# A change to a kernel

A Trainium2 kernel in raw Bass. Each change is traced through the code before it is run; then its result is given, and at the end why.

## The inputs

From the reference program:

~~~python
kernel_name = 'mk_xattn_ffn_d1_seqx_r4_77f853'
~~~

The reference program's inputs, by name, type and shape:

~~~text
x: float32 [8, 256, 256]
ctx_1024: float32 [8, 256, 256]
mask_BxS2_ik1: int32 [8, 256]
L0_ffn_w1_w: float32 [1024, 256]
L0_ffn_w1_s: float32 [1024]
L0_ffn_w2_w: float32 [1024, 256]
L0_ffn_w2_s: float32 [1024]
L0_ffn_h1_w: float32 [1024, 1024]
L0_ffn_h1_s: float32 [1024]
L0_ffn_h2_w: float32 [1024, 1024]
L0_ffn_h2_s: float32 [1024]
L0_ffn_w3_w: float32 [256, 1024]
L0_ffn_w3_s: float32 [256]
~~~

## The kernel

This version passes the check below. Parts that the changes do not touch are left out, as marked.

~~~python
from contextlib import ExitStack
import concourse.bass as bass
from concourse import mybir
F32 = mybir.dt.float32
F32R = mybir.dt.float32r
BF16 = mybir.dt.bfloat16
I32 = mybir.dt.int32
U16 = mybir.dt.uint16
ALU = mybir.AluOpType
ACT = mybir.ActivationFunctionType
AXIS = mybir.AxisListType
P = 128
BATCH, SEQ, EMB, HID = 8, 256, 256, 1024
PAIR = 2
TOK = PAIR * SEQ
TILES = BATCH // PAIR
ROWS = TOK // P
EC = EMB // P
HC = HID // P
# ... lines 20 to 27 stand in the diff
DOWN_P = HC * EMB // PIECE
# ... lines 29 to 39 stand in the diff
    ctx_v = ctx_rows_d.rearrange("(t r p) d -> t p r d", p=P, r=ROWS)
    out_v = out.rearrange("(t r p) d -> t p r d", p=P, r=ROWS)
    stack = ExitStack()
    with stack:
        def sb(name, shape, dt=F32):
            return stack.enter_context(nc.sbuf_tensor(name, shape, dt))
        def sem(name):
            return stack.enter_context(nc.semaphore(name))
        weights = sb("weights", [P, PIECES, PIECE], F32R)
        h_hi = [sb(f"h_hi{n}", [P, HC, TOK], F32R) for n in range(2)]
        h_lo = [sb(f"h_lo{n}", [P, HC, TOK], F32R) for n in range(2)]
        xn_hi = sb("xn_hi", [P, EC, TOK], F32R)
        xn_lo = sb("xn_lo", [P, EC, TOK], F32R)
        x_in = sb("x_in", [P, ROWS, EMB])
        x_attn = sb("x_attn", [P, ROWS, EMB])
        residual = sb("residual", [P, ROWS, EMB])
        ctx_rows = sb("ctx_rows", [P, ROWS, EMB])
        ctx_cols = sb("ctx_cols", [P, EC, TOK])
        mask = sb("mask", [P, PAIR, KEYS])
        work = sb("work", [P, ROWS * EMB])
        turned = sb("turned", [P, EC * TOK])
        gate = sb("gate", [P, 2, TOK])
        act32 = sb("act32", [P, 3, TOK])
# ... lines 63 to 69 stand in the diff
        flag_out = sb("flag_out", [P, 2])
        ones = sb("ones", [P, P])
        stats = sb("stats", [P, ROWS, 6])
        mean_var = sb("mean_var", [P, ROWS, 2])
        var_eps = sb("var_eps", [P, ROWS])
        rstd = sb("rstd", [P, ROWS])
        minus_half = sb("minus_half", [P, ROWS])
        row_max = sb("row_max", [P, ROWS])
        neg_max = sb("neg_max", [P, ROWS])
        row_sum = sb("row_sum", [P, ROWS])
        zero_col = sb("zero_col", [P, 1])
        table_out = sb("table_out", [P, 2])
        inv_sum = sb("inv_sum", [P, ROWS])
        xn = work[:].rearrange("p (r d) -> p r d", r=ROWS)
# ... lines 84 to 93 stand in the diff
        down_scale_in = sem("down_scale_in")
        x_loaded = [sem(f"x_loaded{b}") for b in range(PAIR)]
        ctx_cols_in = sem("ctx_cols_in")
        ctx_rows_in = sem("ctx_rows_in")
        mask_loaded = sem("mask_loaded")
        out_stored = sem("out_stored")
        ident_made = sem("ident_made")
        idle_made = sem("idle_made")
        tri_made = sem("tri_made")
        pool_step = sem("pool_step")
        rstd_ready = sem("rstd_ready")
        ones_made = sem("ones_made")
        flag_mm = sem("flag_mm")
        flag_ready = sem("flag_ready")
        low_summed = sem("low_summed")
        q_evacuated = sem("q_evacuated")
        probs_ready = sem("probs_ready")
        xn_hi_ready = sem("xn_hi_ready")
# ... lines 112 to 115 left out
        stats_step = sem("stats_step")
        moments = sem("moments")
        xn_ready = sem("xn_ready")
        maxed = sem("maxed")
        mask_step = sem("mask_step")
        mask_made = sem("mask_made")
        neg_ready = sem("neg_ready")
        inv_ready = sem("inv_ready")
        probs_evac = [sem(f"probs_evac{b}") for b in range(PAIR)]
        x_attn_done = sem("x_attn_done")
        xn_split = sem("xn_split")
# ... lines 127 to 131 left out
        q_turned = sem("q_turned")
        scores_done = sem("scores_done")
        probs_turned = sem("probs_turned")
# ... lines 135 to 150 stand in the diff
        @block.sync
        def _(sp):
            def load_queries(t):
                for b in range(PAIR):
                    rows = slice(2 * b, 2 * b + 2)
                    sp.dma_start(x_in[:, rows], x_v[t][:, rows]).then_inc(x_loaded[b], 16)
# ... lines 157 to 163 stand in the diff
                sp.wait_ge(x_attn_done, ROWS * t)
                load_queries(t)
# ... lines 166 to 168 left out
            def stage(n):
                sp.dma_start(staged_d[n], weights_d[n]).then_inc(staged[n], 16)
            def load_piece(n):
                sp.wait_ge(staged[n], 16)
                sp.dma_start(weights[:, n].bitcast(F32), staged_d[n]).then_inc(loaded[n], 16)
            def store(t):
# ... lines 175 to 189 stand in the diff
            for n in range(2, PIECES):
# ... lines 191 to 196 stand in the diff
                    sp.wait_ge(x_attn_done, ROWS)
                    load_queries(1)
                if n == FLAG_PIECES[HID1C][1] - 1:
# ... lines 200 to 205 stand in the diff
            for t in range(TILES - 2, TILES):
                store(t)
            sp.wait_ge(out_stored, 16 * ROWS * TILES)
        @block.gpsimd
        def _(pool):
            steps = [0]
            def chain(ins):
                ins.then_inc(pool_step, 1)
                steps[0] += 1
                pool.wait_ge(pool_step, steps[0])
# ... lines 216 to 264 stand in the diff
            def set_residual(t):
                act.wait_ge(x_attn_done, ROWS * (t + 1))
                if not isinstance(t, int) or t > 0:
                    act.wait_ge(out_stored, 16 * ROWS * t)
                nc.scalar.activation(residual[:], x_attn[:], ACT.Copy).then_inc(residual_set, 1)
            def hi_part(t, c):
                act.wait_ge(gated, HC * t + c + 1)
                nc.scalar.activation(h_hi[0][:, c], act32[:, c % 3], ACT.Copy).then_inc(hi_done, 1)
            def first_layer(t, tests=()):
# ... lines 274 to 279 stand in the diff
                                             scale=gate_scale[:, c:c + 1]).then_inc(gate_done, 1)
                    if c >= 1:
# ... lines 282 to 307 left out
                    load_table(1, ACT.Silu)
            def load_table(n, function):
# ... lines 310 to 327 stand in the diff
            after = ((0, 0), (0, 0), (0, 1), (0, 1), (0, 2), (0, 3), (0, 4), (0, 5), (0, 6), (0, 7),
                     (1, 0), (1, 0), (1, 1), (1, 1), (1, 2))
# ... lines 330 to 336 left out
        def _(dve):
# ... lines 338 to 385 stand in the diff
                                                   op0=ALU.mult, op1=ALU.add).then_inc(x_attn_done, 1)
            def stats_after_attention(t, b):
# ... lines 388 to 405 stand in the diff
                                        ).then_inc(flag_ready, 1)
            def first_layer(t):
                for c in range(HC + 1):
                    if t == 0 and c == 6:
                        take_flag(HID1A)
                    if c < HC:
                        dve.wait_ge(up_mm, HC * t + c + 1)
# ... lines 413 to 415 left out
                        nc.vector.scalar_tensor_tensor(out=act32[:, c % 3], in0=ring[(2 * c + 1) % RING][:],
# ... lines 417 to 423 stand in the diff
            def split_hidden(t, layer, c):
# ... lines 425 to 427 left out
                nc.vector.tensor_copy(h_hi[buf][:, c], act32[:, n % 3]).then_inc(hi_made, 1)
# ... lines 429 to 443 left out
            def tile(t, more=True):
                first_layer(t)
                for layer in range(2):
                    for c in range(HC):
# ... lines 448 to 459 left out
                        if at == (0, 0):
                            for r in range(ROWS):
                                if r % 2 == 0:
                                    dve.wait_ge(x_loaded[r // 2], 16 * (t + 2))
                                norm_stats(r, x_in)
                        if at in ((0, 1), (1, HID2_CHUNKS[2][0])):
                            for r in range(ROWS):
                                norm_moments(r)
# ... lines 468 to 475 stand in the diff
                        if at == (1, HID2_CHUNKS[0][1] - 1):
# ... lines 477 to 485 left out
                if more:
                    for b in range(PAIR):
                        split_xn(t + 1, b)
# ... lines 489 to 518 stand in the diff
                tile(t)
            tile(TILES - 1, more=False)
        @block.tensor
        def _(pe):
# ... lines 523 to 529 stand in the diff
                    ins.then_inc(done, 1)
# ... lines 531 to 537 stand in the diff
                            ins = nc.tensor.matmul(att[b][:, cols], q_cols[:, b, c, q * P:(q + 1) * P],
                                                   ctx_cols[:, c, b * SEQ:b * SEQ + (q + 1) * P],
# ... lines 540 to 546 stand in the diff
                ins.then_inc(probs_turned, 1)
# ... lines 548 to 554 stand in the diff
                        ins = nc.tensor.matmul(att[b][:, q * EMB:(q + 1) * EMB],
# ... lines 556 to 569 stand in the diff
                    for which, done in ((0, gate_mm), (1, up_mm)):
# ... lines 571 to 577 stand in the diff
                                                       stop=(k == EC - 1 and part is xn_lo))
                        if toks.stop == TOK:
                            ins.then_inc(done, 1)
# ... lines 581 to 599 left out
            def down(t, dt):
                last = HC - 1
                for r, chunks in ((0, range(last)), (1, range(last)), (0, (last,)), (1, (last,)),
# ... lines 603 to 606 left out
                    for k in chunks:
# ... lines 608 to 611 left out
                        for part in (h_hi[0], h_lo[0]):
                            ins = nc.tensor.matmul(bank[:, 0:EMB], part[:, k, r * P:(r + 1) * P].bitcast(dt), w,
                                                   start=(k == 0 and part is h_hi[0]),
                                                   stop=(k == last and part is h_lo[0]))
                    if chunks[-1] == last:
# ... lines 617 to 622 stand in the diff
                with pe.Else():
                    products(F32)
            def sum_flag(flag):
                first, end = FLAG_PIECES[flag]
                pe.wait_ge(low_summed, end)
# ... lines 628 to 642 stand in the diff
                hid1(HID1B, 3)
                sum_flag(HID1C)
                hid1(HID1B, 4)
# ... lines 646 to 665 stand in the diff
                for b in range(PAIR):
                    attend(1, b)
# ... lines 668 to 670 left out
            def tile(t, more=True):
# ... lines 672 to 691 left out
                if more:
                    turn_rows(t + 1, 1, xn_turned)
                segment(LAST, lambda dt: down(t, dt))
# ... lines 695 to 716 stand in the diff
            tile(TILES - 1, more=False)
def kernel(**inputs):
# ... lines 719 to 726 left out
    key_mask = np.asarray(inputs["mask_BxS2_ik1"])
    gate_up = np.stack([chunked(inputs["L0_ffn_w1_w"], HC), chunked(inputs["L0_ffn_w2_w"], HC)], axis=2)
    gate_up = gate_up.reshape(GU_P, 2, P, PIECE // 2).transpose(0, 2, 1, 3).reshape(GU_P, P, PIECE)
    hidden = [chunked(inputs[f"L0_ffn_h{n}_w"], HC).reshape(H_P, P, PIECE) for n in (1, 2)]
    down = chunked(inputs["L0_ffn_w3_w"], 1).reshape(P, DOWN_P, PIECE).transpose(1, 0, 2)
    scales = np.stack([np.asarray(inputs[f"L0_ffn_{n}_s"]).reshape(HC, P).T for n in ("w1", "w2", "h1", "h2")], axis=1)
    arrays = {
# ... lines 734 to 740 stand in the diff
    }
# ... lines 742 to 748 left out
~~~

## The check

Each version is built for the chip and then run in the instruction-level simulator with its race detector on. The run must end, and the outputs must be finite and agree with the reference within bounds. A version can fail by a data race, a semaphore race, a deadlock, NaN or inf, wrong values, a read of memory that it has not written, or a refusal by the build. The simulator fills memory that was never written with NaN and refuses most reads of bytes that still belong to an earlier tile. The race detector takes semaphore waits and drains, with what follows from them, as order. Queue order serves between TensorE's matmuls and transposes, except in the row-tile case below; on another engine it does not order a compute instruction's write after an earlier compute instruction's read, whatever the distance. It also counts as data races, when nothing orders them, two engines on one PSUM bank and 32-partition quadrant, reads included; two matmuls from different row tiles of one tiling mode into one bank and quadrant; and two Pool instructions in which different Q7 cores both read or both write the same 16 partitions, the cores being counted from each operand's start partition. A wait on an engine's compute instruction covers its earlier compute instructions. Most reads of SBUF or PSUM bytes last written under another tensor's name are refused, padding included.

## Change 1, to the kernel above

~~~diff
--- before.py
+++ after.py
@@ -20,8 +20,8 @@
 KEYS = P + SEQ
 EPS = 1e-5
 SCALE = float(EMB) ** -0.5
-MASKED = -1.5e38
-FLOOR = -1.0e37
+MASKED = -5.0e35
+FLOOR = -1.0e35
 PIECE = 1024
 GU_P = 2 * EC * HID // PIECE
 H_P = HC * HID // PIECE
@@ -29,11 +29,12 @@
 PIECES = GU_P + 2 * H_P + DOWN_P
 HID1_CHUNKS = ((0, 3), (3, 5), (5, 8))
 HID2_CHUNKS = ((0, 3), (3, 5), (5, 8))
-GATE_UP_A, GATE_UP_B, HID1A, HID1B, HID1C, HID2A, HID2B, LAST = range(8)
-FLAG_ENDS = (2, 4, 7, 9, 12, 15, 17, PIECES)
+GATE_UP_A, GATE_UP_B, GATE_UP_C, HID1A, HID1B, HID1C, HID2A, HID2B, LAST = range(9)
+FLAG_ENDS = (1, 2, 4, 7, 9, 12, 15, 17, PIECES)
 FLAG_PIECES = tuple(zip((0, *FLAG_ENDS), FLAG_ENDS))
 RING = 6
 CH = 3 * HC
+FIRST_ROWS = (1, 0, 3, 2)
 def xattn_ffn(nc, x, ctx_rows_d, ctx_cols_d, mask_d, weights_d, scales_d, down_scale_d, out):
     staged_d = nc.dram_tensor("weights_staged", [PIECES, P, PIECE], F32).ap()
     x_v = x.rearrange("(t r p) d -> t p r d", p=P, r=ROWS)
@@ -63,7 +64,7 @@
         down_scale = sb("down_scale", [P, EMB])
         scales = sb("scales", [P, 4, HC])
         ident = sb("ident", [P, P])
-        tri = sb("tri", [P, P])
+        tri = sb("tri", [P, PAIR, P])
         scaled = sb("scaled", [P, 2, EMB])
         low_sums = sb("low_sums", [P, PIECES])
         seg_flags = sb("seg_flags", [P, len(FLAG_PIECES)])
@@ -84,10 +85,14 @@
         probs = work[:, 0:PAIR * KEYS].rearrange("p (b k) -> p b k", b=PAIR)
         q_cols = turned[:].rearrange("p (b c t) -> p b c t", b=PAIR, c=EC)
         test_out = scaled[:].rearrange("p n d -> p (n d)").bitcast(BF16)
+        xn_first = act32[:, 0:2].rearrange("p n (r d) -> p (n r) d", d=EMB)
+        first_pieces = [h_hi[1][:, 2 * n:2 * n + 2].rearrange("p c t -> p (c t)") for n in range(2)]
+        raw_pieces = [gate[:].rearrange("p n t -> p (n t)"), residual[:].rearrange("p r d -> p (r d)")]
         probs_t = turned[:, 0:PAIR * KEYS].rearrange("p (b k) -> p b k", b=PAIR)
         gate_scale, up_scale, h1_scale, h2_scale = (scales[:, n] for n in range(4))
         att = [stack.enter_context(nc.psum_tensor(f"att{n}", [P, 512], F32)) for n in range(2)]
         ring = [stack.enter_context(nc.psum_tensor(f"ring{n}", [P, 512], F32)) for n in range(RING)]
+        first_bank = [ring[0], ring[1], att[0], att[1]]
         staged = [sem(f"staged{n}") for n in range(PIECES)]
         loaded = [sem(f"loaded{n}") for n in range(PIECES)]
         scales_in = sem("scales_in")
@@ -135,16 +140,37 @@
         attended = sem("attended")
         xn_turned = sem("xn_turned")
         gate_mm = sem("gate_mm")
+        raw_in = [sem(f"raw_in{n}") for n in range(2)]
+        first_copied = sem("first_copied")
+        first_stats = sem("first_stats")
+        first_moments = sem("first_moments")
+        first_rstd = sem("first_rstd")
+        first_dev = [sem(f"first_dev{r}") for r in range(ROWS)]
+        first_turned = sem("first_turned")
+        first_q = [sem(f"first_q{r}") for r in range(ROWS)]
+        first_scores = [sem(f"first_scores{r}") for r in range(ROWS)]
+        first_maxed = sem("first_maxed")
+        first_neg = [sem(f"first_neg{r}") for r in range(ROWS)]
+        first_probs = [sem(f"first_probs{r}") for r in range(ROWS)]
+        first_probs_turned = [sem(f"first_probs_turned{r}") for r in range(ROWS)]
+        first_probs_t = [sem(f"first_probs_t{r}") for r in range(ROWS)]
+        first_inv = sem("first_inv")
+        first_attended = [sem(f"first_attended{r}") for r in range(ROWS)]
+        first_xn = [sem(f"first_xn{r}") for r in range(ROWS)]
+        first_xn_turned = [sem(f"first_xn_turned{r}") for r in range(ROWS)]
+        first_xn_hi = [sem(f"first_xn_hi{r}") for r in range(ROWS)]
         up_mm = sem("up_mm")
         hid_mm = sem("hid_mm")
         down_mm = sem("down_mm")
         def flag_bank(flag):
             first, end = FLAG_PIECES[flag]
-            if flag == GATE_UP_A:
-                return ring[4][:, 0:end - first]
+            if flag in (GATE_UP_A, GATE_UP_B):
+                return ring[4][:, 8 * flag:8 * flag + end - first]
             if flag <= HID1C:
                 return att[0][:, 0:end - first]
             return att[1][:, KEYS:KEYS + end - first]
+        def probs_cols(r):
+            return slice(0, P) if r % 2 == 0 else slice(P, KEYS)
         def key_cols(q):
             return slice(0, P) if q == 0 else slice(P, KEYS)
         block = stack.enter_context(nc.Block())
@@ -157,7 +183,7 @@
             def load_keys(t):
                 sp.dma_start(ctx_cols[:], ctx_cols_d[t]).then_inc(ctx_cols_in, 16)
             def load_mask(t):
-                sp.dma_start(mask[:].bitcast(I32), mask_d[t].partition_broadcast(P)).then_inc(mask_loaded, 16)
+                sp.dma_start(mask[:, :, P:KEYS].bitcast(I32), mask_d[t].partition_broadcast(P)).then_inc(mask_loaded, 16)
             def load_values(t):
                 sp.dma_start(ctx_rows[:], ctx_v[t]).then_inc(ctx_rows_in, 16)
             def load_next(t):
@@ -175,15 +201,15 @@
                 for r in range(ROWS):
                     sp.wait_ge(result_done, ROWS * t + r + 1)
                     sp.dma_start(out_v[t][:, r], residual[:, r]).then_inc(out_stored, 16)
+            def load_raw(n):
+                sp.dma_start(raw_pieces[n], weights_d[n]).then_inc(raw_in[n], 16)
             load_queries(0)
+            load_mask(0)
             load_keys(0)
-            stage(0)
-            load_mask(0)
-            stage(1)
-            load_piece(0)
+            load_raw(0)
             load_values(0)
+            load_raw(1)
             stage(2)
-            load_piece(1)
             sp.dma_start(scales[:], scales_d).then_inc(scales_in, 16)
             stage(3)
             ahead = 2
@@ -191,6 +217,8 @@
                 load_piece(n)
                 if n + ahead < PIECES:
                     stage(n + ahead)
+                if n in (FLAG_PIECES[HID1C][0], FLAG_PIECES[HID1C][0] + 1):
+                    stage(n - FLAG_PIECES[HID1C][0])
                 if n == FLAG_PIECES[HID1A][0]:
                     sp.dma_start(down_scale[:], down_scale_d.partition_broadcast(P)).then_inc(down_scale_in, 16)
                 if n == FLAG_PIECES[HID1B][0]:
@@ -200,6 +228,8 @@
                     load_keys(1)
                     load_mask(1)
                     load_values(1)
+            for n in range(2):
+                load_piece(n)
             for t in range(TILES - 2):
                 load_next(t + 2)
                 store(t)
@@ -216,49 +246,92 @@
             chain(nc.gpsimd.memset(ident[:], 0.0))
             nc.gpsimd.affine_select(out=ident[:], in_=ident[:], compare_op=ALU.not_equal, fill=1.0, base=0,
                                     pattern=[[-1, P]], channel_multiplier=1).then_inc(ident_made, 1)
-            nc.gpsimd.memset(minus_half[:], -0.5).then_inc(ident_made, 1)
+            chain(nc.gpsimd.memset(minus_half[:], -0.5))
             chain(nc.gpsimd.memset(tri[:], 0.0))
-            nc.gpsimd.affine_select(out=tri[:], in_=tri[:], compare_op=ALU.is_ge, fill=MASKED, base=0,
-                                    pattern=[[-1, P]], channel_multiplier=1).then_inc(tri_made, 1)
+            chain(nc.gpsimd.affine_select(out=tri[:], in_=tri[:], compare_op=ALU.is_ge, fill=MASKED, base=0,
+                                          pattern=[[0, PAIR], [-1, P]], channel_multiplier=1))
             nc.gpsimd.memset(ones[:], 1.0).then_inc(ones_made, 1)
-            pool.wait_ge(ident_made, 2)
-            def make_rstd(t, norm, rows=range(ROWS)):
-                pool.wait_ge(moments, ROWS * (2 * t + norm) + rows[-1] + 1)
-                cols = slice(rows[0], rows[-1] + 1)
+            def make_mask(t):
+                pool.wait_ge(mask_loaded, 16 * (t + 1))
+                chain(nc.gpsimd.tensor_scalar(mask[:, :, P:KEYS], mask[:, :, P:KEYS].bitcast(I32), 0.0, MASKED,
+                                              ALU.is_equal, ALU.mult))
+                nc.gpsimd.tensor_tensor(mask[:, :, 2 * P:KEYS], mask[:, :, 2 * P:KEYS], tri[:], op=ALU.add
+                                        ).then_inc(mask_made, 1)
+                nc.gpsimd.tensor_tensor(mask[:, :, 0:P], mask[:, :, P:2 * P], tri[:], op=ALU.add
+                                        ).then_inc(mask_made, 1)
+            def rstd_of(cols):
                 chain(nc.gpsimd.tensor_scalar(var_eps[:, cols], mean_var[:, cols, 1], 1.0, EPS, ALU.mult, ALU.add))
-                nc.gpsimd.tensor_tensor(rstd[:, cols], var_eps[:, cols], minus_half[:, cols], op=ALU.pow
-                                        ).then_inc(rstd_ready, len(rows))
-            make_rstd(0, 0, range(0, 2))
-            make_rstd(0, 0, range(2, ROWS))
-            make_rstd(0, 1, range(0, 2))
-            make_rstd(0, 1, range(2, ROWS))
+                return nc.gpsimd.tensor_tensor(rstd[:, cols], var_eps[:, cols], minus_half[:, cols], op=ALU.pow)
+            def make_rstd(t, norm):
+                pool.wait_ge(moments, ROWS * (2 * (t - 1) + norm + 1))
+                rstd_of(slice(0, ROWS)).then_inc(rstd_ready, 1)
+            def first_rstd_of(rows, count):
+                pool.wait_ge(first_moments, count)
+                rstd_of(slice(min(rows), max(rows) + 1)).then_inc(first_rstd, len(rows))
+            def first_weights(n):
+                pool.wait_ge(raw_in[n], 16)
+                nc.gpsimd.tensor_copy(first_pieces[n], raw_pieces[n]).then_inc(first_copied, 1)
+            make_mask(0)
+            first_rstd_of((0, 1), 2)
+            first_rstd_of((2, 3), 4)
+            first_weights(0)
+            first_rstd_of((1,), 5)
+            first_rstd_of((0,), 6)
+            first_weights(1)
+            first_rstd_of((2, 3), 8)
             for t in range(1, TILES):
                 make_rstd(t, 0)
+                make_mask(t)
                 make_rstd(t, 1)
         @block.scalar
         def _(act):
-            def test_piece(n):
-                act.wait_ge(loaded[n], 16)
+            def test_piece(n, piece=None, landed=None):
+                act.wait_ge(landed or loaded[n], 16)
                 if n:
                     act.wait_ge(low_summed, n)
-                low = weights[:, n].bitcast(U16)[:, 0:2 * PIECE:2]
+                low = (weights[:, n] if piece is None else piece).bitcast(U16)[:, 0:2 * PIECE:2]
                 nc.scalar.activation(test_out, low, ACT.Copy, accum_out=low_sums[:, n:n + 1]
                                      ).then_inc(low_summed, 1)
             def evacuate_q(t):
                 for b in range(PAIR):
-                    act.wait_ge(q_turned, PAIR * t + b + 1)
-                    nc.scalar.activation(turned[:, b * 512:(b + 1) * 512], att[b][:], ACT.Copy, scale=SCALE
+                    act.wait_ge(q_turned, PAIR * (t - 1) + b + 1)
+                    nc.scalar.activation(turned[:, b * 512:(b + 1) * 512], att[b][:], ACT.Copy, scale=-SCALE
                                          ).then_inc(q_evacuated, 1)
+            def first_deviation(r, count):
+                act.wait_ge(first_moments, count)
+                nc.scalar.activation(xn[:, r], x_in[:, r], ACT.Identity, bias=mean_var[:, r, 0:1], scale=-1.0
+                                     ).then_inc(first_dev[r], 1)
+            def first_queries(r):
+                act.wait_ge(first_turned, FIRST_ROWS.index(r) + 1)
+                b, q = divmod(r, 2)
+                nc.scalar.activation(q_cols[:, b, :, q * P:(q + 1) * P],
+                                     first_bank[r][:, 0:EMB].rearrange("p (c t) -> p c t", c=EC), ACT.Copy,
+                                     scale=-SCALE).then_inc(first_q[r], 1)
+            def first_exponentials(r):
+                act.wait_ge(first_neg[r], 1)
+                cols = probs[:, r // 2, probs_cols(r)]
+                nc.scalar.activation(cols, cols, ACT.Exp, bias=neg_max[:, r:r + 1], scale=rstd[:, r:r + 1],
+                                     accum_out=row_sum[:, r:r + 1]).then_inc(first_probs[r], 1)
+            def first_evacuate_probs(r):
+                act.wait_ge(first_probs_turned[r], 1)
+                cols = probs_cols(r)
+                nc.scalar.activation(probs_t[:, r // 2, cols], first_bank[r][:, cols], ACT.Copy
+                                     ).then_inc(first_probs_t[r], 1)
+            def first_split(r):
+                act.wait_ge(first_xn_turned[r], 1)
+                nc.scalar.activation(xn_hi[:, :, r * P:(r + 1) * P],
+                                     first_bank[r][:, 0:EMB].rearrange("p (c t) -> p c t", c=EC), ACT.Copy
+                                     ).then_inc(first_xn_hi[r], 1)
             def exponentials(t):
                 for n in range(ROWS):
                     b, cols = n // 2, key_cols(n % 2)
                     if n % 2 == 0:
-                        act.wait_ge(neg_ready, PAIR * t + b + 1)
+                        act.wait_ge(neg_ready, PAIR * (t - 1) + b + 1)
                     nc.scalar.activation(probs[:, b, cols], probs[:, b, cols], ACT.Exp, bias=neg_max[:, n:n + 1],
-                                         accum_out=row_sum[:, n:n + 1]).then_inc(probs_ready, 1)
+                                         scale=rstd[:, n:n + 1], accum_out=row_sum[:, n:n + 1]).then_inc(probs_ready, 1)
             def split_xn(t):
                 for b in range(PAIR):
-                    act.wait_ge(xn_turned, PAIR * t + b + 1)
+                    act.wait_ge(xn_turned, PAIR * (t - 1) + b + 1)
                     nc.scalar.activation(xn_hi[:, :, b * SEQ:(b + 1) * SEQ],
                                          att[b][:].rearrange("p (c t) -> p c t", c=EC), ACT.Copy
                                          ).then_inc(xn_hi_ready, 1)
@@ -274,6 +347,8 @@
                 for c in range(HC + 1):
                     if c < HC:
                         act.wait_ge(gate_mm, HC * t + c + 1)
+                        if t == 0 and c < 2:
+                            act.wait_ge(up_mm, c + 1)
                         if c >= 2 or not isinstance(t, int) or t > 0:
                             act.wait_ge(gated, HC * t + c - 1)
                         nc.scalar.activation(gate[:, c % 2], ring[2 * c % RING][:], ACT.Silu,
@@ -310,18 +385,26 @@
                 nc.scalar.activation(table_out[:, n:n + 1], zero_col[:], function)
             act.wait_ge(down_free, ROWS)
             load_table(0, ACT.Exp)
-            evacuate_q(0)
-            exponentials(0)
-            act.wait_ge(probs_turned, PAIR)
-            nc.scalar.activation(probs_t[:, 1], att[1][:, 0:KEYS], ACT.Copy).then_inc(probs_evac[1], 1)
+            first_deviation(1, 1)
+            first_queries(1)
+            first_queries(0)
+            first_deviation(3, 3)
+            first_deviation(2, 4)
+            first_exponentials(1)
+            first_exponentials(0)
+            first_evacuate_probs(0)
+            test_piece(0, raw_pieces[0], raw_in[0])
+            first_exponentials(3)
+            first_evacuate_probs(3)
+            test_piece(1, raw_pieces[1], raw_in[1])
+            first_exponentials(2)
+            first_split(1)
+            first_evacuate_probs(2)
+            first_split(0)
             load_table(1, ACT.Silu)
-            for n in range(*FLAG_PIECES[GATE_UP_A]):
-                test_piece(n)
-            split_xn(0)
-            act.wait_ge(flag_mm, GATE_UP_A + 1)
-            nc.scalar.activation(flag_out[0:1], flag_bank(GATE_UP_A)[0:1], ACT.Copy,
-                                 accum_out=seg_flags[0:1, GATE_UP_A:GATE_UP_A + 1]).then_inc(flag_ready, 1)
-            for n in range(*FLAG_PIECES[GATE_UP_B]):
+            first_split(3)
+            first_split(2)
+            for n in range(*FLAG_PIECES[GATE_UP_C]):
                 test_piece(n)
             act.wait_ge(scales_in, 16)
             tests = {"first layer": list(range(*FLAG_PIECES[HID1A]))}
@@ -338,48 +421,42 @@
             def norm_stats(r, src):
                 nc.vector.bn_stats(out=stats[:, r], in_=src[:, r]).then_inc(stats_step, 1)
             def wait_stats(t, norm, r):
-                dve.wait_ge(stats_step, ROWS * (2 * t + norm) + r + 1)
+                dve.wait_ge(stats_step, ROWS * (2 * (t - 1) + norm) + r + 1)
             def norm_moments(r):
                 nc.vector.bn_aggr(out=mean_var[:, r], in_=stats[:, r]).then_inc(moments, 1)
             def normalise(t, norm, src, r):
-                if r % 2 == 0:
-                    dve.wait_ge(moments, ROWS * (2 * t + norm) + r + 2)
-                    dve.wait_ge(rstd_ready, ROWS * (2 * t + norm) + (r + 2 if isinstance(t, int) and t == 0 else ROWS))
-                nc.vector.tensor_scalar(xn[:, r], src[:, r], mean_var[:, r, 0:1], rstd[:, r:r + 1],
+                if r == 0:
+                    dve.wait_ge(moments, ROWS * (2 * (t - 1) + norm + 1))
+                    if norm:
+                        dve.wait_ge(rstd_ready, 2 * t)
+                factor = rstd[:, r:r + 1] if norm else -1.0
+                nc.vector.tensor_scalar(xn[:, r], src[:, r], mean_var[:, r, 0:1], factor,
                                         ALU.subtract, ALU.mult).then_inc(xn_ready, 1)
-            def make_mask(t):
-                dve.wait_ge(mask_loaded, 16 * (t + 1))
-                nc.vector.tensor_scalar(mask[:], mask[:].bitcast(I32), 0.0, MASKED, ALU.is_equal, ALU.mult
-                                        ).then_inc(mask_step, 1)
-                dve.wait_ge(mask_step, t + 1)
-                for b in range(PAIR):
-                    for at in (0, KEYS - P):
-                        ins = nc.vector.tensor_tensor(mask[:, b, at:at + P], mask[:, b, at:at + P], tri[:],
-                                                      op=ALU.add)
-                ins.then_inc(mask_made, 1)
             def wait_scores(t):
-                dve.wait_ge(mask_made, t + 1)
-                dve.wait_ge(scores_done, PAIR * (t + 1))
+                dve.wait_ge(mask_made, 2 * (t + 1))
+                dve.wait_ge(rstd_ready, 2 * t - 1)
+                dve.wait_ge(scores_done, PAIR * t)
             def mask_and_max(t, b):
                 for n in (2 * b, 2 * b + 1):
                     cols = key_cols(n % 2)
                     nc.vector.tensor_tensor_reduce(out=probs[:, b, cols], in0=att[b][:, cols], in1=mask[:, b, cols],
                                                    scale=1.0, scalar=FLOOR, op0=ALU.add, op1=ALU.max,
                                                    accum_out=row_max[:, n:n + 1]).then_inc(maxed, 1)
-                dve.wait_ge(maxed, ROWS * t + 2 * b + 2)
-                nc.vector.tensor_scalar(neg_max[:, 2 * b:2 * b + 2], row_max[:, 2 * b:2 * b + 2], -1.0, None, ALU.mult
-                                        ).then_inc(neg_ready, 1)
+                dve.wait_ge(maxed, ROWS * (t - 1) + 2 * b + 2)
+                cols = slice(2 * b, 2 * b + 2)
+                nc.vector.scalar_tensor_tensor(out=neg_max[:, cols], in0=row_max[:, cols], scalar=-1.0,
+                                               in1=rstd[:, cols], op0=ALU.mult, op1=ALU.mult).then_inc(neg_ready, 1)
             def evacuate_probs(t, b):
-                dve.wait_ge(probs_turned, PAIR * t + b + 1)
+                dve.wait_ge(probs_turned, PAIR * (t - 1) + b + 1)
                 nc.vector.tensor_copy(probs_t[:, b], att[b][:, 0:KEYS]).then_inc(probs_evac[b], 1)
             def add_attention(t, b):
                 if b == 0:
-                    dve.wait_ge(probs_ready, ROWS * (t + 1))
+                    dve.wait_ge(probs_ready, ROWS * t)
                     nc.vector.reciprocal(inv_sum[:], row_sum[:]).then_inc(inv_ready, 1)
-                    dve.wait_ge(inv_ready, t + 1)
-                if b == 0 and (not isinstance(t, int) or t > 0):
+                    dve.wait_ge(inv_ready, t)
+                if b == 0:
                     dve.wait_ge(residual_set, t)
-                dve.wait_ge(attended, PAIR * t + b + 1)
+                dve.wait_ge(attended, PAIR * (t - 1) + b + 1)
                 for r in (2 * b, 2 * b + 1):
                     nc.vector.scalar_tensor_tensor(out=x_attn[:, r], in0=att[b][:, (r % 2) * EMB:][:, 0:EMB],
                                                    scalar=inv_sum[:, r:r + 1], in1=x_in[:, r],
@@ -388,18 +465,64 @@
                 for r in (2 * b, 2 * b + 1):
                     dve.wait_ge(x_attn_done, ROWS * t + r + 1)
                     norm_stats(r, x_attn)
-            def moments_after_attention(t, b):
-                for r in (2 * b, 2 * b + 1):
-                    wait_stats(t, 1, r)
-                    norm_moments(r)
             def split_xn(t, b):
                 toks = slice(b * SEQ, (b + 1) * SEQ)
-                dve.wait_ge(xn_hi_ready, PAIR * t + b + 1)
+                dve.wait_ge(xn_hi_ready, PAIR * (t - 1) + b + 1)
                 nc.vector.tensor_tensor(xn_lo[:, :, toks], att[b][:].rearrange("p (c t) -> p c t", c=EC),
                                         xn_hi[:, :, toks].bitcast(F32), op=ALU.subtract).then_inc(xn_split, 1)
             def lo_part(t, n, buf, c):
                 nc.vector.tensor_tensor(h_lo[buf][:, c], act32[:, n % 3], h_hi[buf][:, c].bitcast(F32),
                                         op=ALU.subtract).then_inc(split, 1)
+            def first_moments_of(r, src, count):
+                nc.vector.bn_stats(out=stats[:, r], in_=src[:, r]).then_inc(first_stats, 1)
+                dve.wait_ge(first_stats, count)
+                nc.vector.bn_aggr(out=mean_var[:, r], in_=stats[:, r]).then_inc(first_moments, 1)
+            def first_deviation(r, count):
+                dve.wait_ge(first_moments, count)
+                nc.vector.tensor_scalar(xn[:, r], x_in[:, r], mean_var[:, r, 0:1], -1.0, ALU.subtract, ALU.mult
+                                        ).then_inc(first_dev[r], 1)
+            def first_queries(r):
+                dve.wait_ge(first_turned, FIRST_ROWS.index(r) + 1)
+                b, q = divmod(r, 2)
+                nc.vector.tensor_scalar(q_cols[:, b, :, q * P:(q + 1) * P],
+                                        first_bank[r][:, 0:EMB].rearrange("p (c t) -> p c t", c=EC), -SCALE, None,
+                                        ALU.mult).then_inc(first_q[r], 1)
+            def first_max(r):
+                dve.wait_ge(first_scores[r], 1)
+                nc.vector.tensor_tensor_reduce(out=probs[:, r // 2, probs_cols(r)],
+                                               in0=first_bank[r][:, 0:(r % 2 + 1) * P],
+                                               in1=mask[:, r // 2, probs_cols(r)], scale=1.0, scalar=FLOOR,
+                                               op0=ALU.add, op1=ALU.max, accum_out=row_max[:, r:r + 1]
+                                               ).then_inc(first_maxed, 1)
+                dve.wait_ge(first_maxed, FIRST_ROWS.index(r) + 1)
+                nc.vector.scalar_tensor_tensor(out=neg_max[:, r:r + 1], in0=row_max[:, r:r + 1], scalar=-1.0,
+                                               in1=rstd[:, r:r + 1], op0=ALU.mult, op1=ALU.mult
+                                               ).then_inc(first_neg[r], 1)
+            def first_evacuate_probs(r):
+                dve.wait_ge(first_probs_turned[r], 1)
+                cols = probs_cols(r)
+                nc.vector.tensor_copy(probs_t[:, r // 2, cols], first_bank[r][:, cols]).then_inc(first_probs_t[r], 1)
+            def first_inverse(rows, count):
+                for r in rows:
+                    dve.wait_ge(first_probs[r], 1)
+                cols = slice(min(rows), max(rows) + 1)
+                nc.vector.reciprocal(inv_sum[:, cols], row_sum[:, cols]).then_inc(first_inv, 1)
+                dve.wait_ge(first_inv, count)
+            def first_attention(r, count):
+                dve.wait_ge(first_attended[r], 1)
+                nc.vector.scalar_tensor_tensor(out=x_attn[:, r], in0=first_bank[r][:, 0:EMB], scalar=inv_sum[:, r:r + 1],
+                                               in1=x_in[:, r], op0=ALU.mult, op1=ALU.add).then_inc(x_attn_done, 1)
+                dve.wait_ge(x_attn_done, FIRST_ROWS.index(r) + 1)
+                first_moments_of(r, x_attn, count)
+            def first_normalise(r, count):
+                dve.wait_ge(first_rstd, count)
+                nc.vector.tensor_scalar(xn_first[:, r], x_attn[:, r], mean_var[:, r, 0:1], rstd[:, r:r + 1],
+                                        ALU.subtract, ALU.mult).then_inc(first_xn[r], 1)
+            def first_split(r):
+                dve.wait_ge(first_xn_hi[r], 1)
+                toks = slice(r * P, (r + 1) * P)
+                nc.vector.tensor_tensor(xn_lo[:, :, toks], first_bank[r][:, 0:EMB].rearrange("p (c t) -> p c t", c=EC),
+                                        xn_hi[:, :, toks].bitcast(F32), op=ALU.subtract).then_inc(xn_split, 1)
             def take_flag(flag):
                 dve.wait_ge(flag_mm, flag + 1)
                 nc.vector.tensor_reduce(seg_flags[0:1, flag:flag + 1], flag_bank(flag)[0:1], axis=AXIS.X, op=ALU.add
@@ -417,7 +540,7 @@
                                                        scalar=up_scale[:, c:c + 1], in1=gate[:, c % 2],
                                                        op0=ALU.mult, op1=ALU.mult).then_inc(gated, 1)
                     if t == 0 and c == 0:
-                        take_flag(GATE_UP_B)
+                        take_flag(GATE_UP_C)
                     if c >= 1:
                         dve.wait_ge(hi_done, HC * t + c)
                         lo_part(t, c - 1, 0, c - 1)
@@ -468,8 +591,6 @@
                         if at == (0, 2):
                             for r in range(ROWS):
                                 normalise(t + 1, 0, x_in, r)
-                        if at == (0, 4):
-                            make_mask(t + 1)
                         if at == (0, HC - 1):
                             for b in range(PAIR):
                                 mask_and_max(t + 1, b)
@@ -489,30 +610,39 @@
                 results(t)
             nc.vector.memset(zero_col[:], 0.0).then_inc(down_free, ROWS)
             nc.vector.memset(h_lo[0][:, 0].bitcast(F32), 0.0).then_inc(idle_made, 1)
-            for b in range(PAIR):
-                dve.wait_ge(x_loaded[b], 16)
-                for r in (2 * b, 2 * b + 1):
-                    norm_stats(r, x_in)
-                for r in (2 * b, 2 * b + 1):
-                    wait_stats(0, 0, r)
-                    norm_moments(r)
-            for r in range(ROWS):
-                normalise(0, 0, x_in, r)
-            dve.wait_ge(tri_made, 1)
-            make_mask(0)
-            dve.wait_ge(mask_made, 1)
-            for b in range(PAIR):
-                dve.wait_ge(scores_done, b + 1)
-                mask_and_max(0, b)
-            evacuate_probs(0, 0)
-            for b in range(PAIR):
-                add_attention(0, b)
-                stats_after_attention(0, b)
-                moments_after_attention(0, b)
-            for r in range(ROWS):
-                normalise(0, 1, x_attn, r)
-            for b in range(PAIR):
-                split_xn(0, b)
+            dve.wait_ge(x_loaded[0], 16)
+            first_moments_of(1, x_in, 1)
+            first_moments_of(0, x_in, 2)
+            first_deviation(0, 2)
+            dve.wait_ge(x_loaded[1], 16)
+            first_moments_of(3, x_in, 3)
+            first_moments_of(2, x_in, 4)
+            dve.wait_ge(mask_made, 2)
+            dve.wait_ge(first_rstd, 2)
+            first_max(1)
+            first_max(0)
+            first_queries(3)
+            first_queries(2)
+            first_evacuate_probs(1)
+            dve.wait_ge(first_rstd, 4)
+            first_max(3)
+            first_inverse((0, 1), 1)
+            first_attention(1, 5)
+            first_attention(0, 6)
+            first_max(2)
+            first_normalise(1, 5)
+            first_split(1)
+            first_normalise(0, 6)
+            first_inverse((2, 3), 2)
+            first_split(0)
+            take_flag(GATE_UP_A)
+            first_attention(3, 7)
+            first_attention(2, 8)
+            take_flag(GATE_UP_B)
+            for r in (3, 2):
+                first_normalise(r, 8)
+            for r in (3, 2):
+                first_split(r)
             dve.wait_ge(scales_in, 16)
             tile(0)
             for t in range(1, TILES - 1):
@@ -523,7 +653,7 @@
             def turn_rows(t, norm, done):
                 for b in range(PAIR):
                     for r in (2 * b, 2 * b + 1):
-                        pe.wait_ge(xn_ready, ROWS * (2 * t + norm) + r + 1)
+                        pe.wait_ge(xn_ready, ROWS * (2 * (t - 1) + norm) + r + 1)
                         for c in range(EC):
                             at = c * SEQ + r % 2 * P
                             ins = nc.tensor.transpose(att[b][:, at:at + P], xn[:, r, c * P:(c + 1) * P], ident[:])
@@ -531,7 +661,7 @@
             def scores(t):
                 pe.wait_ge(ctx_cols_in, 16 * (t + 1))
                 for b in range(PAIR):
-                    pe.wait_ge(q_evacuated, PAIR * t + b + 1)
+                    pe.wait_ge(q_evacuated, PAIR * (t - 1) + b + 1)
                     for q in range(2):
                         cols = key_cols(q)
                         for c in range(EC):
@@ -540,7 +670,7 @@
                                                    start=(c == 0), stop=(c == EC - 1))
                     ins.then_inc(scores_done, 1)
             def turn_probs(t, b):
-                pe.wait_ge(probs_ready, ROWS * t + 2 * b + 2)
+                pe.wait_ge(probs_ready, ROWS * (t - 1) + 2 * b + 2)
                 for n in range(KEYS // P):
                     ins = nc.tensor.transpose(att[b][:, n * P:(n + 1) * P], probs[:, b, n * P:(n + 1) * P],
                                               ident[:])
@@ -548,7 +678,7 @@
             def attend(t, b):
                 if b == 0:
                     pe.wait_ge(ctx_rows_in, 16 * (t + 1))
-                pe.wait_ge(probs_evac[b], t + 1)
+                pe.wait_ge(probs_evac[b], t)
                 for q in range(2):
                     for k in range(q + 1):
                         n = k + q
@@ -556,14 +686,20 @@
                                                probs_t[:, b, n * P:(n + 1) * P], ctx_rows[:, 2 * b + k],
                                                start=(k == 0), stop=(k == q))
                 ins.then_inc(attended, 1)
-            def gate_and_up(t, chunks, dt):
-                ahead = [c for c in chunks if c < RING // 2 and t == 0]
-                order = [(c, b, slice(b * SEQ, (b + 1) * SEQ)) for b in range(PAIR) for c in ahead]
-                order += [(c, None, slice(0, TOK)) for c in chunks if c not in ahead]
-                for c, b, toks in order:
-                    if c == 0:
-                        pe.wait_ge(xn_split, PAIR * (t + 1) if b is None else PAIR * t + b + 1)
-                    elif c < RING // 2 and b != 1:
+            def gate_and_up(t, chunks, dt, batch=None):
+                def piece(n):
+                    if t > 0 or n >= 2:
+                        return weights[:, n]
+                    return first_pieces[n] if dt == F32R else raw_pieces[n]
+                for c in chunks:
+                    toks = slice(0, TOK) if batch is None else slice(batch * SEQ, (batch + 1) * SEQ)
+                    if c == 0 and t == 0:
+                        pe.wait_ge(xn_split, 2 * (batch + 1))
+                    elif c == 0:
+                        pe.wait_ge(xn_split, ROWS + PAIR * t)
+                        for n in range(2):
+                            pe.wait_ge(loaded[n], 16)
+                    elif c < RING // 2 and t > 0:
                         pe.wait_ge(down_free, ROWS * t + 2 * c)
                     elif c >= RING // 2:
                         pe.wait_ge(gated, HC * t + c - 2)
@@ -571,7 +707,7 @@
                         bank = ring[(2 * c + which) % RING]
                         for k in range(EC):
                             at = ((c % 2 * 2 + which) * EC + k) * P
-                            w = weights[:, c // 2, at:at + P].bitcast(dt)
+                            w = piece(c // 2)[:, at:at + P].bitcast(dt)
                             for part in (xn_hi, xn_lo):
                                 ins = nc.tensor.matmul(bank[:, toks], w, part[:, k, toks].bitcast(dt),
                                                        start=(k == 0 and part is xn_hi),
@@ -617,6 +753,8 @@
                         ins.then_inc(down_mm, 1)
             def segment(flag, products):
                 pe.wait_ge(flag_ready, flag + 1)
+                if flag in (GATE_UP_A, GATE_UP_B):
+                    pe.wait_ge(first_copied, flag + 1)
                 value = pe.value_load(seg_flags[0:1, flag:flag + 1].bitcast(I32), min_val=0, max_val=2**31 - 1)
                 with pe.If(value == 0):
                     products(F32R)
@@ -628,15 +766,21 @@
                 nc.tensor.matmul(flag_bank(flag), ones[:], low_sums[:, first:end], start=True, stop=True
                                  ).then_inc(flag_mm, 1)
             def first_tile():
-                gate_up = lambda flag, chunks: segment(flag, lambda dt: gate_and_up(0, chunks, dt))
+                gate_up = lambda flag, chunks, b=None: segment(flag, lambda dt: gate_and_up(0, chunks, dt, b))
                 hid1 = lambda flag, *chunks: segment(flag, lambda dt: hidden(0, 0, chunks, dt))
                 hid2 = lambda flag, *chunks: segment(flag, lambda dt: hidden(0, 1, chunks, dt))
-                gate_up(GATE_UP_A, (0, 1, 2))
+                gate_up(GATE_UP_A, (0, 1), 0)
                 sum_flag(GATE_UP_B)
-                gate_up(GATE_UP_A, (3,))
-                gate_up(GATE_UP_B, (4, 5))
+                gate_up(GATE_UP_B, (2,), 0)
+                first_turn_xn(3)
+                first_turn_xn(2)
+                gate_up(GATE_UP_A, (0, 1), 1)
+                gate_up(GATE_UP_B, (2,), 1)
+                gate_up(GATE_UP_B, (3,))
+                sum_flag(GATE_UP_C)
+                gate_up(GATE_UP_C, (4, 5))
                 sum_flag(HID1A)
-                gate_up(GATE_UP_B, (6, 7))
+                gate_up(GATE_UP_C, (6, 7))
                 hid1(HID1A, 0, 1)
                 sum_flag(HID1B)
                 hid1(HID1A, 2)
@@ -646,20 +790,20 @@
                 pe.wait_ge(flag_ready, HID1C + 1)
                 turn_rows(1, 0, q_turned)
                 hid1(HID1C, 5, 6)
-                pe.wait_ge(q_evacuated, 2 * PAIR)
+                pe.wait_ge(q_evacuated, PAIR)
                 sum_flag(HID2A)
                 hid1(HID1C, 7)
                 pe.wait_ge(flag_ready, HID2A + 1)
                 scores(1)
                 hid2(HID2A, 0, 1)
-                pe.wait_ge(maxed, 2 * ROWS)
+                pe.wait_ge(maxed, ROWS)
                 sum_flag(HID2B)
                 hid2(HID2A, 2)
                 pe.wait_ge(flag_ready, HID2B + 1)
                 for b in range(PAIR):
                     turn_probs(1, b)
                 hid2(HID2B, 3)
-                pe.wait_ge(probs_evac[1], 2)
+                pe.wait_ge(probs_evac[1], 1)
                 sum_flag(LAST)
                 hid2(HID2B, 4)
                 pe.wait_ge(flag_ready, LAST + 1)
@@ -695,22 +839,69 @@
             def stay_busy(n):
                 for _ in range(n):
                     nc.tensor.matmul(ring[RING - 1][:], h_lo[0][:, 0, 0:P], h_lo[0][:, 0], start=True, stop=True)
+            def first_turn(r):
+                pe.wait_ge(first_dev[r], 1)
+                for c in range(EC):
+                    ins = nc.tensor.transpose(first_bank[r][:, c * P:(c + 1) * P], xn[:, r, c * P:(c + 1) * P], ident[:])
+                ins.then_inc(first_turned, 1)
+            def first_score(r):
+                b, q = divmod(r, 2)
+                pe.wait_ge(first_q[r], 1)
+                for c in range(EC):
+                    ins = nc.tensor.matmul(first_bank[r][:, 0:(q + 1) * P], q_cols[:, b, c, q * P:(q + 1) * P],
+                                           ctx_cols[:, c, b * SEQ:b * SEQ + (q + 1) * P],
+                                           start=(c == 0), stop=(c == EC - 1))
+                ins.then_inc(first_scores[r], 1)
+            def first_turn_probs(r):
+                cols = probs_cols(r)
+                pe.wait_ge(first_probs[r], 1)
+                for at in range(cols.start, cols.stop, P):
+                    ins = nc.tensor.transpose(first_bank[r][:, at:at + P], probs[:, r // 2, at:at + P], ident[:])
+                ins.then_inc(first_probs_turned[r], 1)
+            def first_attend(r):
+                b, q = divmod(r, 2)
+                cols = probs_cols(r)
+                pe.wait_ge(first_probs_t[r], 1)
+                for k in range(q + 1):
+                    at = cols.start + k * P
+                    ins = nc.tensor.matmul(first_bank[r][:, 0:EMB], probs_t[:, b, at:at + P], ctx_rows[:, 2 * b + k],
+                                           start=(k == 0), stop=(k == q))
+                ins.then_inc(first_attended[r], 1)
+            def first_turn_xn(r):
+                pe.wait_ge(first_xn[r], 1)
+                for c in range(EC):
+                    ins = nc.tensor.transpose(first_bank[r][:, c * P:(c + 1) * P], xn_first[:, r, c * P:(c + 1) * P],
+                                              ident[:])
+                ins.then_inc(first_xn_turned[r], 1)
             pe.wait_ge(idle_made, 1)
-            stay_busy(10)
-            pe.wait_ge(ident_made, 2)
-            turn_rows(0, 0, q_turned)
-            scores(0)
+            stay_busy(7)
+            pe.wait_ge(ident_made, 1)
+            first_turn(1)
+            first_turn(0)
+            pe.wait_ge(ctx_cols_in, 16)
+            first_score(1)
+            first_score(0)
+            first_turn(3)
+            first_turn(2)
             stay_busy(2)
-            turn_probs(0, 0)
-            stay_busy(1)
-            turn_probs(0, 1)
-            for b in range(PAIR):
-                attend(0, b)
-            stay_busy(13)
-            turn_rows(0, 1, xn_turned)
+            first_turn_probs(1)
+            first_score(3)
+            first_turn_probs(0)
+            pe.wait_ge(ctx_rows_in, 16)
+            first_attend(1)
+            first_score(2)
+            first_attend(0)
+            first_turn_probs(3)
+            stay_busy(2)
+            first_attend(3)
+            stay_busy(4)
+            first_turn_xn(1)
+            first_turn_probs(2)
+            stay_busy(2)
+            first_turn_xn(0)
+            first_attend(2)
             pe.wait_ge(ones_made, 1)
             sum_flag(GATE_UP_A)
-            stay_busy(2)
             first_tile()
             for t in range(1, TILES - 1):
                 tile(t)
@@ -734,7 +925,7 @@
         "in_x": x,
         "in_ctx_rows": ctx.reshape(BATCH * SEQ, EMB),
         "in_ctx_cols": ctx.reshape(TILES, TOK, EC, P).transpose(0, 3, 2, 1),
-        "in_mask": np.concatenate([key_mask[:, 0:P], key_mask], axis=1).reshape(TILES, PAIR * KEYS),
+        "in_mask": key_mask.reshape(TILES, PAIR, SEQ),
         "in_weights": np.concatenate([gate_up, *hidden, down]),
         "in_scales": scales,
         "in_down_scale": np.asarray(inputs["L0_ffn_w3_s"]),
~~~

### Trace

1. Hunks in order.
   - Constants: MASKED -5e35, FLOOR -1e35. A flag GATE_UP_C is added, ends (1,2,4,7,9,12,15,17,22). FIRST_ROWS is (1,0,3,2).
   - `tri` becomes [P,2,P]. Aliases: `xn_first` on `act32`, `first_pieces` on `h_hi[1]`, `raw_pieces` on `gate` and `residual`, `first_bank` on ring0, ring1, att0, att1.
   - About 53 semaphores are added, and flags A and B move to ring[4] columns 0 and 8.
   - SP: raw loads of pieces 0 and 1; their staged loads move late; the mask load covers P:KEYS.
   - Pool: builds masks, first rstd values and two weight copies.
   - ACT and DVE: row-wise first tile; rstd folded into Exp; counts shifted to t-1.
   - PE: row-wise first tile, gate/up by batch, new waits. Host mask loses its duplicate.

2. Space. Large tensors: weights 90112, h 65536, xn_hi/lo 8192, four row tensors 16384, ctx_cols 4096, mask 3072, work 4096, turned 4096, gate 4096, act32 6144, down_scale 1024, scales 128, ident 512, tri 1024, scaled 2048, ones 512: 211072 bytes. The small ones add 384, giving 211456, with a few hundred for padding. The Trainium skill's SBUF page puts usable space at about 208 KiB, 212992. It fits. Semaphores stay under the 256 on the core, of which some are reserved, and PSUM keeps 8 banks.

3. Mask. Pool waits `mask_loaded` 16, chains the compare over P:KEYS, then adds `tri` into 2P:KEYS and writes 0:P from P:2P plus `tri`. The adds touch disjoint outputs and neither reads the other's output. `tri` is chained. `mask_made` reaches 2 and DVE waits 2. For tile 1, does the DMA overwrite a mask still in use? SP waits `x_attn_done` 4, after every `first_max`, itself after `mask_made` 2. Closed.

4. Numbers. The deviation is mean-x on both engines: ACT `scale=-1.0` with bias mean, DVE subtract then times -1. With `-SCALE` this gives SCALE*(x-mean). `neg_max` is -max*rstd, and Exp uses scale rstd, so softmax is of rstd*(s-max). The largest rstd is about 316; twice-masked -1e36 gives -3.2e38, still finite. A row whose keys are all masked would sum to 0 here, as it did with the old constants, so the change adds no new case.

5. `work`. xn rows sit at 256r; probs at 384b+cols. `first_max(1)` writes 128..383, over xn rows 0 and 1. It waits `first_scores[1]`, and PE issued `first_turn(1)` and `first_turn(0)` earlier. `first_max(3)` writes 512..767 over xn row 2; PE turned row 2 before `first_score(3)`. `first_max(2)` writes 384..511, over turned row 1. Closed.

6. `turned`. Query row 2 holds 512..639 and 768..895; probs_t row 3 holds 512..767. Can ACT's `first_evacuate_probs(3)` overwrite queries of row 2 before their score? PE order is `first_score(2)`, `first_attend(0)`, `first_turn_probs(3)`, and ACT waits on the last. Row 1's probs_t 128..383 comes after scores 1 and 0; row 2's 384..511 after score 1. Closed.

7. PSUM per row. Row 0, ring0: PE turn, ACT queries, PE score, DVE max, PE turn_probs, ACT evacuate, PE attend, DVE attention, PE turn_xn, ACT split, DVE split. Each step waits on a per-row semaphore or a count matching FIRST_ROWS. Rows 1, 2 and 3 follow the same chain of steps, with DVE in place of ACT for the queries of rows 3 and 2 and for the evacuation of row 1. `stay_busy` uses ring5 only.

8. Cycle test. PE goes turn 1, 0, score 1, 0, turn 3, 2, turn_probs 1, score 3, turn_probs 0, attend 1, score 2, attend 0, turn_probs 3, attend 3, turn_xn 1, turn_probs 2, turn_xn 0, attend 2, flag A. DVE's `first_queries(3)` needs `first_turned` 3, available before turn_probs 1. `first_max(3)` needs score 3, after q3. ACT's `evacuate(0)` needs turn_probs 0, which needs only exp 0 and score 3. ACT `first_split(1)` needs turn_xn 1, which needs attend 3, whose evacuation ACT issued earlier. `evacuate(2)` follows exp 2, whose `first_max(2)` DVE reaches after attend 0. DVE's take of flag A needs attend 2, supplied by ACT's evacuation 2. No cycle.

9. Pool reuse. `var_eps[1]` is rewritten after an unchained pow read it. Is that write ordered? Pool waits `first_moments` 5, and DVE issued moment 5 after waiting `first_rstd` 2, which the pow raised. Rows 2 and 3 use `first_rstd` 4 likewise. `stats` and `mean_var` rewrites follow the same waits, and ACT's mean reads reach DVE through the PE chain. Closed. Counts 2, 4, 5, 6, 8 match DVE's waits.

10. Flags. Segment A waits `flag_ready` 1 before PE writes flag B to ring[4]. Chunk 2 writes ring[4] only after `flag_ready` 2. DVE takes A before attention 3, 2 and B after; PE reaches flag B after `xn_split` 2, given by splits 1 and 0. Flag C goes to att[0], free once batch 1 has waited `xn_split` 4. Take C comes at DVE chunk 0, and PE chunk 3 needs only `gated` 1, raised before that take. Closed.

11. Raw pieces. In the F32 branch chunk 0 reads raw columns 0..511, which are `gate[:,0]`, and chunk 1 reads `gate[:,1]`. ACT writes `gate[:,0]` once `up_mm` is 1 and `gate[:,1]` once it is 2, so both reads are finished. Pool's copy is covered by `first_copied`, and ACT's own test read by `low_summed` through PE. Piece 1 in `residual` is read by chunks 2 and 3. `set_residual(0)` waits only `x_attn_done` 4; its call position is left out, so this cannot be decided here. Any place after ACT has waited for `gate_mm` 5 is safe.

12. `xn_first` overlaps act32[:,0:2]; DVE's first act32 write waits `up_mm` 1, after all xn turns. `first_pieces` in h_hi[1] is rewritten only after hidden-layer matmuls, later on PE. Batch 1's start clears bits in banks whose batch 0 groups are complete, so no partial sum is lost; the PSUM page in the Trainium skill says only bits are cleared, not data.

13. Late loads. Stages 0 and 1 are issued at n=9 and 10, loads after the loop; tile 1 waits `loaded[0]` and `loaded[1]` at chunk 0. No printed tile 0 read of those weights remains.

14. Shifted counts at t=1: `xn_ready` 1..4, `q_turned` 1 and 2, `q_evacuated` 2, `maxed` 4, `probs_evac` 1, `rstd_ready` 1 then 2, `xn_split` 4+2=6. All agree with their increments. At t=3, `rstd_ready` 5 and 6, and `xn_split` 10 also agree. The left-out part of PE's `tile` names flags that cannot be seen.

15. Weighing. No fault is established. The riskiest new access is ACT's write of `gate` over raw weights in the F32 branch, closed by `act.wait_ge(up_mm, c + 1)`. The open remainder is the position of `set_residual(0)` and the hidden flag uses. The forecast is a pass.

Verdict before the run: it passes the check (chance of passing: 82 in 100).

### Result

The version passed the check. It also gave the right result on a Trainium2 chip.

## Why change 1 passed

A near version failed with a data race:

~~~text
RaceCondition: Single-core race (core 0)
READ(weights) without proper synchronization with prior op WRITE(weights) that updates loaded0 to 16, but this READ only waited on loaded0 >= 0. The prior op is SDMA packets on HWDGE queue of SP (qSPDynamicHW) engines 0,1,2,3,4,5,6,7,8,9,10,11,12,13,14,15 (#56 on engine 0).
Prior Instruction I-130 :  SP DMACopy wait:S[staged0]>=16 out=[dt.float32@weights_set:[[22528, 128], [1, 1024]]] in=[dt.float32@weights_staged_set:[[1024, 128], [1, 1024]]] queue=qSPDynamicHW mode=Copy oob_is_err=True cce_op=AluOpType.bypass single_packet=False ant_dge_precooked=True  update:S[loaded0]+=16
[cut]
~~~

From that version to this one:

~~~diff
--- before.py
+++ after.py
@@ -698,4 +698,6 @@
                     elif c == 0:
                         pe.wait_ge(xn_split, ROWS + PAIR * t)
+                        for n in range(2):
+                            pe.wait_ge(loaded[n], 16)
                     elif c < RING // 2 and t > 0:
                         pe.wait_ge(down_free, ROWS * t + 2 * c)
~~~

The easiest place to break is the reuse of `weights` pieces 0 and 1. In tile 0 `piece(n)` reads `first_pieces` or `raw_pieces`, and ACT's `test_piece` for these two waits on `raw_in`. Formerly ACT's wait on `loaded[n]` reached PE through the flag. For pieces 0 and 1 that chain is gone, and their `load_piece(n)` now comes after SP's main load loop. From tile 1, PE reads `weights[:, n]`.

The near version had only the `xn_split` wait there. Its message names a READ of `weights` that "only waited on loaded0 >= 0" after SP's I-130, the DMA that raises `loaded0` to 16. The reader is likely PE's chunk 0 matmul. This version adds `pe.wait_ge(loaded[n], 16)` for both n at chunk 0. TensorE runs in order, so chunks 1 to 3, which use the same two pieces, are covered as well. Pieces from 2 on keep the `test_piece` wait and the flag.

The rule comes from the message and from the Trainium skill's DMA page: only the full completion count shows that a DMA's data has landed. The chip run also gave the right result; no chip run of the near version is shown.

The trace in hindsight. The forecast was right. Step 13 decided it: raw copies serve tile 0, and tile 1 waits for `loaded[0]` and `loaded[1]` at chunk 0. The trace then ranked the `gate` overwrite as riskiest, whereas the near version broke at the load wait. One detail of step 1 is inexact: flag A was already at ring[4] from column 0, so only flag B moves there, from `att[0]`. No step that the forecast rests on proved false. Step 11 left the place of `set_residual(0)` open, and step 14 left flag names in PE's `tile` open; the simulator pass settles both for the checker only on the branches that it ran. Step 12's claim on when `h_hi[1]` is rewritten rests partly on left-out lines of `split_hidden`.

To carry over. When a first tile is moved to private copies of data, check that a wait on the load, its own or through another engine, still reaches the first later reader of the shared buffer, since the wait that used to reach it through the first tile's test may be gone.
